# A change to a kernel

A Trainium2 kernel in Tile for eight cores. Each change is traced through the code before it is run; then its result is given, and at the end why.

## The inputs

From the reference program:

~~~python
kernel_name = 'mk_adj_seq_d1_adj_r2_ac45ef'
_drawn_inputs = setup_float32
def setup_float32(seed: int=0):
    np.random.seed(seed)
    _w = jnp.asarray
    def _rec_inputs():
        import jax
        import jax.numpy as jnp
        _gk = jax.random.key(0)
        x = -0.0005207 + 1.001 * jax.random.normal(jax.random.fold_in(_gk, 1), (8, 2048, 128), jnp.float32)
        _w = (1.0 + jnp.arange(2048, dtype=jnp.float32)) ** (-0.5)
        _w = _w / _w.mean()
        _pij = jnp.clip(0.000976562 * _w[:, None] * _w[None, :], 0.0, 1.0)
        _a = jax.random.uniform(jax.random.fold_in(_gk, 2), (8, 2048, 2048)) < _pij
        _a = jnp.logical_or(_a, jnp.eye(2048, dtype=bool))
        _af = _a.astype(jnp.float32)
        _af = _af * jax.random.uniform(jax.random.fold_in(_gk, 3), (8, 2048, 2048), jnp.float32, 0.05, 1)
        adj = _af
        return (x, adj)
    x, adj = _rec_inputs()
    def _L0_gnn_setup():
        import jax, jax.numpy as jnp
        import numpy as np
        ALPHA = 0.2
        key = jax.random.key(0)
        ks = jax.random.split(key, 6)
        B, N, F_IN, F_OUT = (4, 2048, 128, 128)
        return {'input': jax.random.normal(ks[0], (B, N, F_IN), dtype=jnp.float32), 'adj': jax.random.uniform(ks[1], (B, N, N), dtype=jnp.float32), 'W': jax.random.normal(ks[2], (F_IN, F_OUT), dtype=jnp.float32) * (np.sqrt(2.0) / np.sqrt(F_IN)), 'a1': jax.random.normal(ks[3], (F_OUT, 1), dtype=jnp.float32) * 0.1, 'a2': jax.random.normal(ks[4], (F_OUT, 1), dtype=jnp.float32) * 0.1, 'bias': jax.random.normal(ks[5], (N, F_OUT), dtype=jnp.float32) * 0.02}
    _L0_gnn_all = _L0_gnn_setup()
    _L0_gnn_in = {k: v for k, v in _L0_gnn_all.items() if k in ('W', 'a1', 'a2', 'bias')}
    del _L0_gnn_all
    return {'x': x, 'adj': adj, 'L0_gnn_W': _L0_gnn_in['W'], 'L0_gnn_a1': _L0_gnn_in['a1'], 'L0_gnn_a2': _L0_gnn_in['a2'], 'L0_gnn_bias': _L0_gnn_in['bias']}
def setup_float32(seed=0):
    import zlib
    import numpy as np
    out = dict(_drawn_inputs(seed))
    spreads = {}
    factors = {'L0_gnn_a1': 3.197, 'L0_gnn_a2': 2.793, 'L0_gnn_bias': 2.837}
    for name, (base, spread) in spreads.items():
        noise = np.random.default_rng([zlib.crc32(name.encode()), seed]).standard_normal(out[name].shape)
        drawn = base * np.exp(spread * noise) if base else spread * noise
        out[name] = jnp.asarray(drawn.astype(out[name].dtype))
    for name, factor in factors.items():
        out[name] = (out[name] * factor).astype(out[name].dtype)
    return out
def setup_inputs():
    return {k: jnp.asarray(v).astype(jnp.bfloat16) for k, v in setup_float32(0).items()}
~~~

## The kernel

This version passes the check below.

~~~python
from contextlib import ExitStack
from concourse import mybir, bass
from concourse.masks import make_identity
from concourse.replica_groups import get_cc_xor_peer_info
B, N, F = 8, 2048, 128
P = 128
NT = N // P
NC, CW = 4, 512
BF = mybir.dt.bfloat16
FH = mybir.dt.float16
F32 = mybir.dt.float32
ACT = mybir.ActivationFunctionType
ALU = mybir.AluOpType
AX = mybir.AxisListType
ET = mybir.EngineType
KIND = "RTRRTTRTTTTTTTTT"
ADD = "BMPDMPBPPDMMDPPP"
XHAT = "DADADDAADDDDDDDD"
ORDER = ("u1 u3 u0 u2 p0 u4 f0 d3 h0 s0 u5 u7 t3 p1 z0 u11 p2 p3 r1 u10 x0 u8 t6 x1 p4 r2 u6 p5 p6 s6 r4 x2 x3 p7 u9 "
         "u14 d9 z6 x4 r6 p8 x5 x6 p9 p10 r7 x7 u12 u13 d12 p11 r9 u15 x8 p12 x9 r11 x10 p13 p14 x11 r13 x12 p15 r14 x13 x14 z15 r15 x15")
POOL = "m1 a2 m4 a2 a5 a5 a7 m10 a7 a8 a8 m11 a14 a14 a13 a13 a15 a15"
GATE = [-1, -1, -1, 0, 0, 1, 4, 4, 4, 5, 8, 8, 8, 12]
PRE_AFTER = 10
UBUFS, HALVED = 8, 3
Z_MAX = 1e25
def input_shard_spec():
    return {
        "x": (("core_a", "core_b", "hbm"), None, None),
        "adj": (("core_a", "core_b", "hbm"), None, None),
    }
def safe_y(tc, nc, epool, wpool, spool, adj_v, xT, hj, wsp, f2, ident, wz, y, scratch, base_rows):
    H = N // 2
    f1 = [epool.tile([P, H], F32, name=f"f1f{h}", tag="u") for h in range(2)]
    for c in range(4):
        for h in range(2):
            nc.tensor.matmul(y[c][:], lhsT=wsp[:, 0, h:h + 1].to_broadcast([P, P]), rhs=xT[:, 512 * c:512 * c + 512],
                             start=(h == 0), stop=(h == 1))
        nc.vector.tensor_copy(out=f1[c // 2][:, 512 * (c % 2):512 * (c % 2) + 512], in_=y[c][:])
    for c in range(4):
        base_rows(c)
    rows = epool.tile([P, NT, P], BF, name="rows", tag="u")
    e = [epool.tile([P, H], F32, name=f"ef{h}", tag="u") for h in range(2)]
    Pt = wpool.tile([P, N], BF, name="Pf", tag="Pt", bufs=5)
    m = spool.tile([P, 4], F32, name="m")
    z = spool.tile([P, 4], F32, name="zf")
    g = spool.tile([P, 1], F32, name="gf")
    xs = spool.tile([P, F], BF, name="xsf")
    xh = spool.tile([P, F], BF, name="xf", bufs=1)
    with tc.For_i(0, NT, 1) as i:
        nc.scalar.dma_start(out=rows[:], in_=adj_v[:, :, bass.ds(i * P, P)])
        nc.vector.tensor_copy(out=g[:], in_=f2[:, bass.ds(i, 1)])
        nc.vector.tensor_copy(out=xs[:], in_=hj[:, bass.ds(i * F, F)])
        for h in range(2):
            nc.vector.tensor_scalar(out=e[h][:], in0=f1[h][:], scalar1=g[:], scalar2=None, op0=ALU.add)
            nc.vector.scalar_tensor_tensor(out=e[h][:], in0=e[h][:], scalar=0.2, in1=e[h][:], op0=ALU.mult, op1=ALU.max)
            a = scratch[:].bitcast(BF)
            for t in range(8):
                nc.tensor.transpose(a[:, t * P:(t + 1) * P], rows[:, 8 * h + t, :], ident[:])
            nc.vector.tensor_tensor(out=e[h][:], in0=a, in1=e[h][:], op=ALU.mult)
            nc.vector.tensor_reduce(out=m[:, h:h + 1], in_=e[h][:], axis=AX.X, op=ALU.max)
        nc.vector.tensor_tensor(out=m[:, 2:3], in0=m[:, 0:1], in1=m[:, 1:2], op=ALU.max)
        nc.vector.tensor_scalar(out=m[:, 3:4], in0=m[:, 2:3], scalar1=-1.0, scalar2=None, op0=ALU.mult)
        for h in range(2):
            nc.scalar.activation(out=Pt[:, H * h:H * h + H], in_=e[h][:], func=ACT.Exp, bias=m[:, 3:4], accum_out=z[:, h:h + 1])
        nc.vector.tensor_tensor(out=z[:, 2:3], in0=z[:, 0:1], in1=z[:, 1:2], op=ALU.add)
        nc.vector.reciprocal(out=z[:, 3:4], in_=z[:, 2:3])
        nc.vector.tensor_scalar(out=xh[:], in0=xs[:], scalar1=z[:, 3:4], scalar2=None, op0=ALU.mult)
        for c in range(4):
            for k in range(4):
                nc.tensor.matmul(y[c][:, k * P:(k + 1) * P], lhsT=Pt[:, 512 * c + k:512 * c + 512:4], rhs=xh[:],
                                 start=False, stop=False, skip_group_check=True)
    for c in range(4):
        nc.tensor.matmul(y[c][:], lhsT=wz[:, 0:P], rhs=wz[:], start=False, stop=True, skip_group_check=True)
def kernel(tc, ins, outs):
    nc = tc.nc
    x, adj = ins["x"], ins["adj"]
    W, a1, a2, bias = ins["L0_gnn_W"], ins["L0_gnn_a1"], ins["L0_gnn_a2"], ins["L0_gnn_bias"]
    out = outs[0]
    with ExitStack() as stack:
        cpool = stack.enter_context(tc.sbuf_pool(name="const", bufs=1))
        epool = stack.enter_context(tc.sbuf_pool(name="ework", bufs=UBUFS))
        wpool = stack.enter_context(tc.sbuf_pool(name="work", bufs=3))
        spool = stack.enter_context(tc.sbuf_pool(name="small", bufs=4))
        yps = stack.enter_context(tc.psum_pool(name="yps", bufs=1))
        psum = ExitStack()
        aps = psum.enter_context(tc.psum_pool(name="aps", bufs=2))
        xT = cpool.tile([P, N], BF, name="xT")
        hj = cpool.tile([P, NT, F], BF, name="hj")
        Wsb = cpool.tile([P, F], BF, name="Wsb")
        a12 = cpool.tile([P, 2], BF, name="a12")
        bi = cpool.tile([P, NT, F], BF, name="bi")
        adj_v = adj[0].rearrange("(t p) j -> p t j", p=P)
        loads, col = [], {}
        for k in range(NT):
            last = next((l for l in reversed(loads) if l[0] == "R"), None)
            if KIND[k] == "R" and last is not None and len(last[1]) == 1:
                last[1].append(k)
                continue
            loads.append((KIND[k], [k], sum(1 if l[0] == "T" else 2 for l in loads)))
        adj_sb = {}
        for i, (kind, tiles, c0) in enumerate(loads):
            tl = cpool.tile([P, N * len(tiles)], BF, name=f"adj{i}")
            for h, k in enumerate(tiles):
                adj_sb[k], col[k] = tl, c0 + h
        def load(i):
            kind, tiles, c0 = loads[i]
            src = adj[0][:, P * c0:P * (c0 + len(tiles))]
            dst = adj_sb[tiles[0]]
            if kind == "T":
                return nc.sync.dma_start_transpose(out=dst[:], in_=src)
            return nc.sync.dma_start(out=dst[:].rearrange("p (t w) -> p t w", t=NT), in_=src.rearrange("(t p) j -> p t j", p=P))
        nc.sync.dma_start(out=Wsb[:], in_=W[:, :])
        nc.sync.dma_start_transpose(out=xT[:], in_=x[0])
        nc.scalar.dma_start(out=a12[:, 0:1], in_=a1[:, :])
        nc.gpsimd.dma_start(out=a12[:, 1:2], in_=a2[:, :])
        ident = cpool.tile([P, P], BF, name="ident")
        make_identity(nc, ident[:])
        f08 = cpool.tile([P, N], FH, name="f08")
        f02 = cpool.tile([P, N], FH, name="f02")
        f12 = cpool.tile([P, NT, 3], F32, name="f12")
        f2 = f12[:, :, 1]
        f2n = f12[:, :, 2]
        wz = cpool.tile([P, 512], BF, name="wz")
        identh = cpool.tile([P, P], FH, name="identh")
        f1s = cpool.tile([P, NT], F32, name="f1s")
        dg = cpool.tile([P, NT, P], BF, name="dg")
        zr = cpool.tile([P, 2 * NT, 2], F32, name="zr")
        zs = cpool.tile([P, 1], F32, name="zs")
        wact = cpool.tile([P, 1], F32, name="wact")
        wa = cpool.tile([P, 3], F32, name="wa")
        WT = cpool.tile([P, F], BF, name="WT")
        wsp = cpool.tile([P, 3, 2], BF, name="wsp")
        ones = cpool.tile([P, 1], F32, name="ones")
        flg = cpool.tile([1, 1], mybir.dt.int32, name="flg")
        every = cpool.tile([P, B, NT * F], BF, name="every")
        sync_on = lambda d, m: tc.add_manual_dep(
            d.ins, m.ins.name, mybir.DependencyInfo(mybir.DependencyClass.Sync, mybir.DependencyReason.DATA), reason="pace the loads")
        with tc.manual_schedule(engines={ET.PE, ET.DVE, ET.Activation, ET.Pool, ET.SP}):
            for i in range(len(loads)):
                if GATE[i] < 0:
                    load(i)
            nc.vector.memset(wz[:], 0.0)
            nc.vector.tensor_copy(out=identh[:], in_=ident[:])
            nc.scalar.activation(out=wact[:], in_=wz[:, 0:1], func=ACT.Exp)
            warm = aps.tile([P, 512], F32, name="warm", tag="aT")
            def warm_mm(n, w=512):
                for _ in range(n):
                    nc.tensor.matmul(warm[:, 0:w], lhsT=wz[:, 0:P], rhs=wz[:, 0:w], start=True, stop=True)
            warm_mm(4)
            wt_ps = yps.tile([P, F], BF, name="wt_ps", tag="y0")
            nc.tensor.transpose(wt_ps[:], Wsb[:], ident[:])
            warm_mm(2)
            nc.vector.tensor_copy(out=WT[:], in_=wt_ps[:])
            wa_ps = yps.tile([P, 2], F32, name="wa_ps", tag="y1")
            nc.tensor.matmul(wa_ps[:], lhsT=WT[:], rhs=a12[:], start=True, stop=True)
            warm_mm(3)
            nc.vector.tensor_copy(out=wa[:, 0:2], in_=wa_ps[:])
            nc.vector.tensor_scalar(out=wa[:, 2:3], in0=wa_ps[:, 1:2], scalar1=-0.8, scalar2=None, op0=ALU.mult)
            nc.vector.tensor_copy(out=wsp[:, :, 0], in_=wa[:])
            nc.vector.tensor_tensor(out=wsp[:, :, 1], in0=wa[:], in1=wsp[:, :, 0], op=ALU.subtract)
            f2_ps = aps.tile([P, NT, 3, 2], F32, name="f2_ps", tag="aT")
            f1_ps = [yps.tile([P, 512], F32, name=f"f1_{c}", tag=f"y{(c + 2) % 4}") for c in range(4)]
            for c in range(4):
                for h in range(2):
                    nc.tensor.matmul(f1_ps[c][:], lhsT=wsp[:, 0, h:h + 1].to_broadcast([P, P]), rhs=xT[:, 512 * c:512 * c + 512],
                                     start=(h == 0), stop=(h == 1))
                if c == 1:
                    for jt in range(NT):
                        nc.tensor.matmul(f2_ps[:, jt], lhsT=xT[:, P * jt:P * jt + P], rhs=wsp[:], start=True, stop=True)
            def evac(eng, dst, c, scale):
                if eng is nc.vector:
                    eng.tensor_scalar(out=dst[:, 512 * c:512 * c + 512], in0=f1_ps[c][:], scalar1=scale, scalar2=None, op0=ALU.mult)
                else:
                    eng.activation(out=dst[:, 512 * c:512 * c + 512], in_=f1_ps[c][:], func=ACT.Copy, scale=scale)
            evac(nc.vector, f08, 0, 0.8)
            for c in range(1, 4):
                evac(nc.scalar, f08, c, 0.8)
            nc.vector.tensor_reduce(out=f12[:], in_=f2_ps[:], axis=AX.X, op=ALU.add)
            if "B" in ADD:
                nc.gpsimd.tensor_scalar(out=f1s[:], in0=f12[:, :, 0], scalar1=0.2, scalar2=None, op0=ALU.mult)
                for h in range(2):
                    nc.gpsimd.tensor_tensor(out=dg[:, 8 * h:8 * h + 8, :], in0=ident[:].unsqueeze(1).to_broadcast([P, 8, P]),
                                            in1=f1s[:, 8 * h:8 * h + 8].unsqueeze(2).to_broadcast([P, 8, P]), op=ALU.mult)
            nc.gpsimd.memset(ones[:], 1.0)
            us, ss, aTs, Pts, xhs, halves = {}, {}, {}, {}, {}, {}
            def st_u(jt, sl=slice(0, N)):
                c = col[jt]
                if jt not in us:
                    us[jt] = epool.tile([P, N], FH, name="u", tag="u")
                nc.vector.tensor_scalar(out=us[jt][:, sl], in0=f08[:, sl], scalar1=f2n[:, c:c + 1], scalar2=f2[:, c:c + 1],
                                        op0=ALU.max, op1=ALU.add)
            def st_a(jt):
                h = halves[jt] = halves.get(jt, -1) + 1
                sl = slice(1024 * h, 1024 * h + 1024)
                nc.gpsimd.tensor_tensor(out=us[jt][:, sl], in0=us[jt][:, sl], in1=f02[:, sl], op=ALU.add)
            def st_d(jt):
                nc.vector.tensor_tensor(out=us[jt][:], in0=us[jt][:], in1=f02[:], op=ALU.add)
            def st_dma(jt):
                nc.gpsimd.dma_start(out=us[jt][:], in_=f02[:], accum_op=ALU.add)
            def block(jt, t):
                _, tiles, c0 = next(l for l in loads if jt in l[1])
                o = P * (len(tiles) * t + col[jt] - c0)
                return adj_sb[jt][:, o:o + P]
            def st_t(jt):
                if KIND[jt] == "T":
                    aTs[jt] = adj_sb[jt][:]
                elif jt not in aTs:
                    aT = aps.tile([P, N], BF, name="aT", tag="aT")
                    for t in range(NT):
                        nc.tensor.transpose(aT[:, t * P:(t + 1) * P], block(jt, t), ident[:])
                    aTs[jt] = aT[:]
            def st_m(jt):
                s = ss[jt] = wpool.tile([P, N], FH, name="s")
                for sl in parts(jt):
                    m = nc.vector.tensor_tensor(out=s[:, sl], in0=aTs[jt][:, sl], in1=us[jt][:, sl], op=ALU.mult)
                for i, after in enumerate(GATE):
                    if after == jt:
                        sync_on(load(i), m)
            def st_e(jt):
                Pt = Pts[jt] = wpool.tile([P, N], BF, name="Pt", tag="Pt", bufs=5)
                for h, sl in enumerate(parts(jt)):
                    nc.scalar.activation(out=Pt[:, sl], in_=ss[jt][:, sl], func=ACT.Exp,
                                         accum_out=zr[:, NT + jt, 0:1] if jt < NT - 1 else zh[:, jt, h:h + 1])
            zh = cpool.tile([P, NT, 2], F32, name="zh")
            def parts(jt):
                return [slice(0, N)] if jt < NT - 1 else [slice(0, N // 2), slice(N // 2, N)]
            def st_s(jt):
                Pt = Pts[jt] = wpool.tile([P, N], BF, name="Pt", tag="Pt", bufs=5)
                for h in range(2):
                    ps = aps.tile([P, 1024], F32, name="sB", tag="aT")
                    for c in range(2):
                        o = 1024 * h + 512 * c
                        nc.tensor.matmul(ps[:, 512 * c:512 * c + 512], lhsT=identh[:], rhs=ss[jt][:, o:o + 512],
                                         start=True, stop=False, skip_group_check=True)
                        for t in range(4):
                            k = 8 * h + 4 * c + t
                            nc.tensor.matmul(ps[:, 512 * c + P * t:512 * c + P * t + P], lhsT=block(jt, k), rhs=dg[:, k, :],
                                             start=False, stop=(t == 3), skip_group_check=True)
                    nc.scalar.activation(out=Pt[:, 1024 * h:1024 * h + 1024], in_=ps[:], func=ACT.Exp, accum_out=zh[:, jt, h:h + 1])
            def st_z(jt):
                nc.vector.tensor_tensor(out=zr[:, NT + jt, 0:1], in0=zh[:, jt, 0:1], in1=zh[:, jt, 1:2], op=ALU.add)
            inv = set()
            def st_r(jt):
                lo = NT + jt - (1 if jt and jt - 1 not in inv else 0)
                nc.vector.reciprocal(out=zr[:, lo:NT + jt + 1, 1], in_=zr[:, lo:NT + jt + 1, 0])
                inv.update((lo - NT, jt))
            def st_x(jt):
                rz = zr[:, NT + jt, 1:2]
                xh = xhs[jt] = spool.tile([P, F], BF, name=f"xh{jt}", bufs=1)
                if XHAT[jt] == "D":
                    nc.vector.tensor_scalar(out=xh[:], in0=hj[:, col[jt], :], scalar1=rz, scalar2=None, op0=ALU.mult)
                else:
                    nc.scalar.activation(out=xh[:], in_=hj[:, col[jt], :], func=ACT.Copy, scale=rz)
            y = []
            def bias_rows(c, start):
                nc.tensor.matmul(y[c][:], lhsT=ident[:], rhs=bi[:, 4 * c:4 * c + 4, :], start=start, stop=False, skip_group_check=True)
            def x_rows(c):
                for k in range(4):
                    nc.tensor.matmul(y[c][:, k * P:(k + 1) * P], lhsT=xT[:, 512 * c + k:512 * c + 512:4], rhs=ident[:],
                                     start=False, stop=False, skip_group_check=True)
            def base_rows(c):
                bias_rows(c, True)
                x_rows(c)
            def st_y(jt):
                for c in range(4):
                    for k in range(4):
                        nc.tensor.matmul(y[c][:, k * P:(k + 1) * P], lhsT=Pts[jt][:, 512 * c + k:512 * c + 512:4], rhs=xhs[jt][:],
                                         start=False, stop=(jt == NT - 1), skip_group_check=True)
            def st_flag():
                for k in range(5):
                    if k == 0:
                        nc.gpsimd.tensor_scalar(out=zr[:, 0:NT, :], in0=f12[:, :, 0:2], scalar1=0.205, scalar2=None, op0=ALU.mult)
                    else:
                        nc.gpsimd.tensor_tensor(out=zr[:, 0:NT, :], in0=zr[:, 0:NT, :], in1=zr[:, 0:NT, :], op=ALU.mult)
            def st_h():
                for c in range(4):
                    h_ps = yps.tile([P, 512], F32, name="h_ps", tag=f"y{(c + 2) % 4}")
                    for k in range(4):
                        o = 512 * c + P * k
                        nc.tensor.matmul(h_ps[:, P * k:P * k + P], lhsT=xT[:, o:o + P], rhs=Wsb[:], start=True, stop=True)
                    nc.scalar.copy(out=hj[:, 4 * c:4 * c + 4, :], in_=h_ps[:])
            if "R" in KIND:
                st_t(KIND.index("R"))
            pool_order = POOL.split()
            cc = None
            toks = ORDER.split()
            have_f02 = False
            first = [int(t[1:]) for t in toks if t[0] == "u"][:HALVED]
            for sl in (slice(0, N // 2), slice(N // 2, N)):
                for k in first:
                    st_u(k, sl)
            for tok in [t for t in toks if t[0] != "u" or int(t[1:]) not in first]:
                op, k = tok[0], int(tok[1:])
                if op == "z" and k == NT - 1:
                    break
                if op == "u":
                    st_u(k)
                elif op == "s":
                    st_s(k)
                elif op == "d":
                    st_d(k)
                elif op == "t":
                    st_t(k)
                elif op == "p":
                    st_t(k)
                    st_m(k)
                    if ADD[k] != "B":
                        st_e(k)
                elif op == "f":
                    nc.scalar.activation(out=f02[:], in_=f08[:], func=ACT.Copy, scale=0.25)
                    have_f02 = True
                elif op == "g":
                    nc.vector.tensor_scalar(out=f02[:], in0=f08[:], scalar1=0.25, scalar2=None, op0=ALU.mult)
                    have_f02 = True
                elif op == "h":
                    st_h()
                elif op == "z":
                    st_z(k)
                elif op == "r":
                    st_r(k)
                else:
                    if k == 0:
                        y += [yps.tile([P, 512], F32, name=f"y{c}", tag=f"y{c}") for c in range(4)]
                        for c in range(4):
                            nc.tensor.matmul(y[c][:], lhsT=wz[:, 0:P], rhs=wz[:], start=True, stop=False, skip_group_check=True)
                    st_x(k)
                    st_y(k)
                if tok == f"p{PRE_AFTER}":
                    for c in range(4):
                        x_rows(c)
                while have_f02 and pool_order and int(pool_order[0][1:]) in us:
                    pt = pool_order.pop(0)
                    (st_a if pt[0] == "a" else st_dma)(int(pt[1:]))
                if cc is None and not pool_order and tok == "p15":
                    st_flag()
                    cc = stack.enter_context(tc.collective(replica_groups=[list(range(8))], shared_outs=[every[:]], sems=14))
            nc.sync.dma_start(out=bi[:].rearrange("p (c k) f -> p c (k f)", c=4),
                              in_=bias[:, :].rearrange("(c p k) f -> p c (k f)", c=4, k=4))
            def take_y(c):
                dst = every[:, 0, 512 * c:512 * c + 512]
                if c % 2 == 0:
                    nc.scalar.copy(out=dst, in_=y[c][:])
                else:
                    nc.vector.tensor_copy(out=dst, in_=y[c][:])
            nc.vector.tensor_reduce(out=zs[:], in_=zr[:, 0:2 * NT - 1, :].rearrange("p t a -> p (t a)"), axis=AX.X, op=ALU.add)
            scratch = aps.tile([P, 512], F32, name="scratch", tag="aT")
            fl = scratch[0:1, 0:1]
            nc.tensor.matmul(fl, lhsT=ones[:], rhs=zs[:], start=True, stop=False)
            for c in range(4):
                bias_rows(c, False)
            st_z(NT - 1)
            st_r(NT - 1)
            st_x(NT - 1)
            for h in range(2):
                nc.tensor.matmul(fl, lhsT=ones[:], rhs=zr[:, 2 * NT - 1, h:h + 1], start=False, stop=(h == 1))
            nc.vector.tensor_scalar(out=flg[:], in0=fl, scalar1=Z_MAX, scalar2=None, op0=ALU.is_le)
            st_y(NT - 1)
            take_y(0)
            take_y(1)
            safe = nc.values_load(flg[0:1, 0:1], engines=[ET.PE, ET.DVE, ET.Activation, ET.SP, ET.Pool], min_val=0, max_val=1)
            with tc.If(safe < 1):
                safe_y(tc, nc, epool, wpool, spool, adj_v, xT, hj[:].rearrange("p t f -> p (t f)"), wsp, f2, ident, wz, y, scratch,
                       base_rows)
                take_y(0)
                take_y(1)
            take_y(2)
            take_y(3)
            psum.close()
        out_v = out.rearrange("b (c p k) f -> p c b (k f)", c=4, k=4)
        pieces = [((1,), 0, 2), ((1,), 2, 4)] + [((r, r + 1), c, c + 1) for r, c in (
            (4, 0), (2, 0), (4, 1), (4, 2), (6, 0), (2, 1), (4, 3), (2, 2), (6, 1), (2, 3), (6, 2), (6, 3))]
        for arm in tc.SwitchCoreId([ET.Pool, ET.SP], n=128):
            rank = arm.logical % 8
            info = {r: get_cc_xor_peer_info(arm.logical - rank + r, r) for r in range(1, 8)}
            if rank:
                to = info[rank]
                for c in range(NC):
                    sl = slice(CW * c, CW * c + CW)
                    sem = next(cc.sems[i] for i, (who, lo, hi) in enumerate(pieces) if rank in who and lo <= c < hi)
                    cc.remote_dma(every[:, rank, sl], every[:, 0, sl], remote_sem=sem,
                                  pid=to.peer_pid, routing_id=to.peer_routing_id, dma_engine_mask=to.peer_dma_mask)
            else:
                cc.wait_entry_barrier(synchronizes=[])
                def write(who, lo, hi):
                    if hi - lo == 1:
                        nc.sync.dma_start(out=out_v[:, lo, who[0]:who[-1] + 1, :],
                                          in_=every[:, who[0]:who[-1] + 1, CW * lo:CW * hi])
                    else:
                        nc.sync.dma_start(out=out_v[:, lo:hi, who[0], :],
                                          in_=every[:, who[0], CW * lo:CW * hi].rearrange("p (c w) -> p c w", c=hi - lo))
                write((0,), 0, 1)
                write((0,), 1, 2)
                write((0,), 2, 3)
                for i, (who, lo, hi) in enumerate(pieces):
                    n = (hi - lo) * sum(bin(info[r].peer_dma_mask).count("1") for r in who)
                    cc.wait_inc(cc.sems[i], n, acquire=[every[:, who[0]:who[-1] + 1, CW * lo:CW * hi]])
                    write(who, lo, hi)
                    if i == 0:
                        write((0,), 3, 4)
~~~

## The check

Each version is built for the chip and then run in the instruction-level simulator with its race detector on. The run must end, and the outputs must be finite and agree with the reference within bounds. A version can fail by a data race, a semaphore race, a deadlock, NaN or inf, wrong values, a read of memory that it has not written, or a refusal by the build. The simulator fills memory that was never written with NaN and refuses most reads of bytes that still belong to an earlier tile. Tile gives a tile its slot at its first write; tiles of one tag take their slots in the order in which the code first writes them, while other ready work may be reordered; a deadlock over slots is found when the kernel is built.

## Change 1, to the kernel above

~~~diff
--- before.py
+++ after.py
@@ -13,13 +13,13 @@
 ALU = mybir.AluOpType
 AX = mybir.AxisListType
 ET = mybir.EngineType
-KIND = "RTRRTTRTTTTTTTTT"
-ADD = "BMPDMPBPPDMMDPPP"
-XHAT = "DADADDAADDDDDDDD"
-ORDER = ("u1 u3 u0 u2 p0 u4 f0 d3 h0 s0 u5 u7 t3 p1 z0 u11 p2 p3 r1 u10 x0 u8 t6 x1 p4 r2 u6 p5 p6 s6 r4 x2 x3 p7 u9 "
-         "u14 d9 z6 x4 r6 p8 x5 x6 p9 p10 r7 x7 u12 u13 d12 p11 r9 u15 x8 p12 x9 r11 x10 p13 p14 x11 r13 x12 p15 r14 x13 x14 z15 r15 x15")
-POOL = "m1 a2 m4 a2 a5 a5 a7 m10 a7 a8 a8 m11 a14 a14 a13 a13 a15 a15"
-GATE = [-1, -1, -1, 0, 0, 1, 4, 4, 4, 5, 8, 8, 8, 12]
+KIND = "RRTRTTRTTTTTTTTT"
+ADD = "BDPMMMBPMPPPDPDP"
+XHAT = "AADADDDDDDDDDDDD"
+ORDER = ("u2 u0 t0 u1 f0 p0 h0 s0 d1 u3 u5 u4 u11 p1 u7 p2 u9 r1 p3 z0 u8 r0 t6 x0 x1 p4 u6 p5 p6 r3 r4 u15 s6 x2 u10 x3 "
+         "p7 u12 z6 p8 x4 r6 p9 r7 u13 x5 x6 p10 d12 p11 x7 r9 u14 x8 x9 r10 p12 x10 p13 r11 d14 x11 p14 r13 x12 x13 p15 r14 x14 z15 r15 x15")
+POOL = "a2 m3 m5 a2 m4 a11 a7 m8 a9 a7 a9 a10 a10 a11 a13 a13 a15 a15"
+GATE = [-1, -1, -1, 0, 2, 2, 3, 5, 6, 6, 8, 8, 11, 12]
 PRE_AFTER = 10
 UBUFS, HALVED = 8, 3
 Z_MAX = 1e25
~~~

### Trace

1. Hunks, in order.
 - `KIND` swaps tiles 1 and 2 between R and T: this touches the `adj` loads, `col`, and PSUM tag `aT`.
 - `ADD` reassigns tiles to B/D/P/M: Pool adds, accumulating DMAs, DVE adds, and `st_s`.
 - `XHAT` alters which engine writes `xh`.
 - `ORDER` alters the sequence of the `u`, `t`, `p`, `s`, `z`, `r`, `x`, `d` steps: tags `u` (8 slots), `s` (3), `Pt` (5), `aT` (2), and columns of `zr`.
 - `POOL` alters the Pool order of `a` and `m`.
 - `GATE` alters which multiply each later load waits on.

2. Loads. With "RRTRTT R…", k=0 opens an R load and k=1 joins it (columns 0,1). T2 has c0=2, R[3,6] has c0=3, T4 is 5, T5 is 6, T7 is 7, and so on to T15 at 15. That is 14 loads, and `GATE` has 14 entries. Every tile is N wide and the byte total is the same: two double R tiles and twelve single T tiles.

3. Does any gate fire after the tile it loads is needed? Load 3 (T4) goes after m0, T5 and T7 after m2, T8 after m3, T9 after m5, T10 and T11 after m6, T12 and T13 after m8, T14 after m11, T15 after m12. Each gate tile precedes the loaded tile in the `p` order 0..15, so the loads are traced before their readers and no wait points forward.

4. Modes. B = 0, 6 (both R, as `block` in `st_s` needs an untransposed tile). D = 1, 12, 14, matching `d1 d12 d14`. M = 3, 4, 5, 8, matching the `m` tokens. P = 2, 7, 9, 10, 11, 13, 15, each with two `a` tokens. `s0 z0 s6 z6` cover the B tiles. The counts agree.

5. Is any Pool add traced after its multiply? A token is popped once `have_f02` holds and `us` has its tile. After f0: a2. After u3: m3. After u5: m5, a2. After u4: m4. After u11: a11. After u7: a7. After u8: m8 a9 a7 a9. After u10: a10 a10 a11. After u13: a13 a13 a15 a15. The second a2 precedes p2, the second a7 precedes p7, and the second a11 precedes p11. The list is empty before `p15`, so `cc` is opened. No add is late.

6. Slots of `u`. First writes go 2,0,1,3,5,4,11,7, filling eight. u9 comes after m0, m1, m2 on DVE. m2 waits for the second a2, which sits behind m3 and m5, whose u3 and u5 are already traced. Later the live count stays at 6 or below (u8: 6, u6: 6, u10: 6, u12: 6). No cycle appears.

7. Slots of `Pt`. Live after p3: 0..3. x0 and x1 release two. p4, p5, s6 make five (2..6). x2 and x3 release two, and p7, p8 make 4..8. x4 then p9 gives 5..9. x5, x6, p10, p11 give 7..11. x7, x8, x9 leave 10, 11, and the tail stays at three or below. Five slots suffice. For `s`, tile 9 reuses tile 6's slot after s6, which is traced earlier. That closes too.

8. Tag `aT`: warm, f2_ps, aT0, sB, sB, aT1, aT3, aT6, sB, sB, scratch. `t0` is a no-op because `st_t(KIND.index("R"))` already filled `aTs[0]`. aT6 follows m3's trace position and needs aT1's slot, freed by m1. The s6 tiles come after m6. `h0` precedes `x0`, so the `y` tags pass from `h_ps` in order. No hold crosses.

9. Reciprocals. `st_r` has `lo = NT + jt - (1 if jt and jt - 1 not in inv else 0)` and reads `zr[:, lo:NT + jt + 1, 0]`. The new order has `p2 u9 r1 p3 z0 u8 r0`. At `r1`, `inv` is empty, so jt=1 gives lo=16 and the instruction reads `zr[:, 16:18, 0]`. Who has written column 16 by then?

10. Column 17 is written by tile 1's Exp through `accum_out=zr[:, NT + jt, 0:1]`. Tile 0 is B: `if ADD[k] != "B": st_e(k)` skips that path, and `st_s` accumulates into `zh[:, 0, h]`. The only writer of `zr[:, 16, 0]` is `st_z(0)`, token `z0`, traced after `r1` on the same VectorE queue. `st_flag` writes columns 0..15 only, and at `p15`. No memset touches `zr`, and the const pool has one buffer per name, so nothing else supplies those bytes. In the old order `z0` stood before `r1`.

11. Could reordering bring `z0` forward? The block is a `manual_schedule` including `ET.DVE`, and `z0` is traced as a write after `r1`'s read, so the dependence goes the other way. The Trainium skill (the PSUM page) calls the VectorE queue strict FIFO. `r1` thus reads column 16 unwritten on every schedule.

12. Does `r0` mend it? At `r0`, lo=16 since jt=0, and it recomputes `zr[:, 16, 1]` after `z0` and before `x0`. The final factor would therefore be right, and `zs` reads good values. The read in `r1` has still taken place, on NaN-filled bytes.

13. Remaining reciprocals: r3 takes 2,3; r4 takes 4; r6 takes 5,6 after `z6`; r7 takes 7; r9 takes 8,9; r10 takes 10; r11 takes 11; r13 takes 12,13; r14 takes 14; r15 takes 15. Each follows its accumulations and precedes its `x`. XHAT's A path uses `ACT.Copy` with a per-partition scale, already used for other tiles.

14. Weighing: slots, gates, Pool order and modes close. The certain fault is `r1` covering tile 0's sum before `z0`. It is met early, as a read of bytes never written; the NaN is only its content, overwritten later, so an output would not show it. The forecast is a stop on that read, with a small remainder for a check that looks only at outputs.

Verdict before the run: it reads memory that it has not written, or goes out of bounds (chance of passing: 7 in 100).

### Result

The version read memory that it had not written, or went out of bounds.

~~~text
concourse.bass_interp.WorkerFailure: Worker process crashed during simulation: 1 (exit code 1), 2 (exit code 1), 3 (exit code 1), 4 (exit code 1), 5 (exit code 1), 6 (exit code 1), 7 (exit code 1), 8 (exit code 1)
Worker 1 raised RuntimeError: Attempt to read data for sbuf tensor zr_147 (id: 33) accessed memory that's partially uninitialized
(The other workers' errors are in this exception's `raised`, and on stderr.)
~~~

## Trying a fix

Step 9 already found it: the uninitialized bytes of `zr_147` on all eight workers are `zr[:, 16, 0]`, read by `r1` before `z0` writes them. Tile 0's sum must come first, so `z0` moves ahead of `r1`; no other reciprocal runs ahead of its sum.

~~~diff
--- before.py
+++ after.py
@@ -17,5 +17,5 @@
 ADD = "BDPMMMBPMPPPDPDP"
 XHAT = "AADADDDDDDDDDDDD"
-ORDER = ("u2 u0 t0 u1 f0 p0 h0 s0 d1 u3 u5 u4 u11 p1 u7 p2 u9 r1 p3 z0 u8 r0 t6 x0 x1 p4 u6 p5 p6 r3 r4 u15 s6 x2 u10 x3 "
+ORDER = ("u2 u0 t0 u1 f0 p0 h0 s0 d1 u3 u5 u4 u11 p1 u7 p2 u9 z0 r1 p3 u8 r0 t6 x0 x1 p4 u6 p5 p6 r3 r4 u15 s6 x2 u10 x3 "
          "p7 u12 z6 p8 x4 r6 p9 r7 u13 x5 x6 p10 d12 p11 x7 r9 u14 x8 x9 r10 p12 x10 p13 r11 d14 x11 p14 r13 x12 x13 p15 r14 x14 z15 r15 x15")
 POOL = "a2 m3 m5 a2 m4 a11 a7 m8 a9 a7 a9 a10 a10 a11 a13 a13 a15 a15"
~~~

Now `r1` inverts columns 16 and 17 after both are written, and `r0` repeats column 16 before `x0` reads it. The earlier `z0` adds no cycle: it waits for the exponentials of `s0`, which stand before tile 1's on ScalarE, and `r1` waits for that one anyway. Slots and byte totals are unchanged. The remaining risk is a second fault in the new order of `u` slots or loads, hidden by the stop. Chance of passing: 88 in 100.

The patched version passed the check.

The run confirms that reading column 16 after `z0` clears the stop, and that no second fault was hidden; the patched version was not run on a chip. The patch cures the fault and gives up no part of the change but the place of `z0`. `r1` after `r0` would also do, with `lo` 17. The cause's "on all eight workers" goes too far: eight crashed, but the printed message names `zr_147` for Worker 1 alone.

## Why change 1 failed

The rule comes from the code and from the message: a reciprocal extends back to a neighbour that is not yet inverted, so both sums must be written before it. In the version before the change `ORDER` had "p1 z0 u11 p2 p3 r1", which put tile 0's `z0` ahead of the reciprocal that reached back to it.

On a chip (not run) only the checker's objection would remain. `r0` rewrites `zr[:, 16, 1]` after `z0` and before `x0`, and `zs` reads `zr` only at the end, so the stray value in that column is overwritten before anything uses it.

The trace in hindsight. Steps 9, 10 and 11 decided it and hold. Step 11 closed the one escape, a `z0` brought forward by reordering. Step 12 foresaw that `r0` overwrites the stray value. The first run stopped at a read of `zr`, and so left the later steps untested in the simulator. The patched version keeps the modes, gates, Pool order and slot counts of steps 2 to 8 and passed, so their findings and those of step 13 are borne out for that order.

To carry over. When an order string or a mode string is redrawn, expand each ranged read, such as a reciprocal that reaches back to an uninverted neighbour, and check that every column in it has a writer traced earlier, by the path that tile's mode takes.
